# A change to a kernel

A Trainium2 kernel in Tile for eight cores. Each change is traced through the code before it is run; then its result is given, and at the end why.

## The inputs

From the reference program:

~~~python
kernel_name = 'mk_prb_d1_jaxref_r8_a50ee6'
~~~

The reference program's inputs, by name, type and shape, before any split over the cores:

~~~text
L0_attn_x: bfloat16 [4, 512, 128]
L0_attn_ln1_g: bfloat16 [128]
L0_attn_ln1_b: bfloat16 [128]
L0_attn_ln2_g: bfloat16 [128]
L0_attn_ln2_b: bfloat16 [128]
L0_attn_W_qkv: bfloat16 [128, 384]
L0_attn_W_O: bfloat16 [128, 128]
L0_attn_b_O: bfloat16 [128]
L0_attn_W_ug: bfloat16 [128, 256]
L0_attn_b_ug: bfloat16 [256]
L0_attn_B_w: bfloat16 [128, 128]
L0_attn_A: bfloat16 [128]
L0_attn_C_w: bfloat16 [128, 128]
L0_attn_mlp_W1: bfloat16 [128, 512]
L0_attn_mlp_b1: bfloat16 [512]
L0_attn_mlp_W2: bfloat16 [512, 128]
L0_attn_mlp_b2: bfloat16 [128]
L0_ffn_router_ln_w: bfloat16 [128]
L0_ffn_router_ln_b: bfloat16 [128]
L0_ffn_router_w: bfloat16 [128, 8]
L0_ffn_router_b: bfloat16 [8]
L0_ffn_exp_ln_w: bfloat16 [8, 128]
L0_ffn_exp_ln_b: bfloat16 [8, 128]
L0_ffn_w1: bfloat16 [8, 128, 512]
L0_ffn_b1: bfloat16 [8, 512]
L0_ffn_w2: bfloat16 [8, 512, 128]
L0_ffn_b2: bfloat16 [8, 128]
L0_ffn_out_ln_w: bfloat16 [128]
L0_ffn_out_ln_b: bfloat16 [128]
~~~

## The kernel

This version passes the check below.

~~~python
import numpy as np
import ml_dtypes
import concourse.bass as bass
from concourse import mybir
A = mybir.ActivationFunctionType
ALU = mybir.AluOpType
AX = mybir.AxisListType
BF = mybir.dt.bfloat16
F32 = mybir.dt.float32
U32 = mybir.dt.uint32
ET = mybir.EngineType
EPS = 1e-5
NEG = -1.0e30
def input_shard_spec():
    return {"L0_attn_x": (("core_a", "core_b"), None, None)}
def _tables():
    c = np.arange(128)
    ident = np.eye(128, dtype=np.float32)
    qsel = (c[:, None] % 32 == c[None, :] % 32).astype(np.float32)
    hmask = ((c[:, None] // 8) % 4 == np.arange(4)[None, :]).astype(np.float32)
    iota = np.tile(np.arange(8, dtype=np.float32)[None, :], (128, 1))
    j = np.arange(512)
    sel = -(c[:, None] % 32 == 2 * (j[None, :] // 128) + (j[None, :] % 128) // 64).astype(np.float32)
    cst = np.concatenate([qsel, hmask, iota], axis=1)
    q = c[:, None] % 32
    kk = np.arange(64)[None, :]
    band = (kk > q) & (kk <= q + 32)
    m = np.where(band, 0.0, NEG).astype(np.float32)
    m0 = np.where(band & (kk >= 32), 0.0, NEG).astype(np.float32)
    dyn = np.zeros((2, 128, 1026), np.float32)
    for h in range(2):
        for b in range(8):
            dyn[h, :, b * 64:(b + 1) * 64] = m0 if (h == 0 and b == 0) else m
        dyn[h, :, 512] = float(h)
        dyn[h, 0:32, 514:1026] = dyn[h, 0:32, 0:512]
        dyn[h, 32:64, 514:1026] = sel[0:32]
    bf = ml_dtypes.bfloat16
    return ident.astype(bf), cst.astype(bf), dyn.astype(bf)
def kernel(tc, ins, outs):
    nc = tc.nc
    I = {k.replace("L0_", ""): v for k, v in ins.items()}
    out = outs[0]
    id_np, cst_np, dyn_np = _tables()
    id_d = nc.inline_tensor(id_np, name="id_tab")
    cst_d = nc.inline_tensor(cst_np, name="cst_tab")
    dyn_d = nc.inline_tensor(dyn_np, name="dyn_tab")
    PE, ACT, DVE, POOL, SP = nc.tensor, nc.scalar, nc.vector, nc.gpsimd, nc.sync
    with tc.sbuf_pool(name="sb", bufs=1) as sb, tc.psum_pool(name="ps", bufs=1) as ps, \
            tc.manual_schedule(engines={ET.PE, ET.Activation, ET.DVE, ET.Pool, ET.SP}):
        def T(shape, dt, name):
            return sb.tile(shape, dt, name=name)
        def bank(tag, bufs, shape=(128, 512), dt=F32, name=None):
            return ps.tile(list(shape), dt, tag=tag, bufs=bufs, name=name or tag)
        def vrow(k):
            return I[k].rearrange("(a d) -> a d", a=1)
        pid = SP.partition_id()
        half = pid % 2
        x0 = I["attn_x"][0]
        x_t = T([128, 4, 128], BF, "x_t")
        ident = T([128, 128], BF, "ident")
        rows1 = T([128, 128], BF, "rows1")
        rowsB = T([128, 128], BF, "rowsB")
        rowsC = T([128, 128], BF, "rowsC")
        b1r = T([128, 512], BF, "b1r")
        mb1r = T([128, 512], BF, "mb1r")
        epst = T([128, 6], F32, "epst")
        mx = [T([128, 32], BF, f"mx{g}") for g in range(4)]
        rq = [T([64, 128], BF, f"rq{g}") for g in range(4)]
        wide = T([128, 512], BF, "wide")
        cst = T([128, 140], BF, "cst")
        DVE.memset(wide[:], 0.0)
        DVE.memset(rows1[:], 0.0)
        DVE.memset(rowsB[:], 0.0)
        DVE.memset(epst[:, 0:1], EPS)
        DVE.memset(epst[:, 1:2], EPS * EPS)
        DVE.memset(epst[:, 2:4], -0.5)
        DVE.memset(epst[:, 4:5], float(np.log(2.0)))
        DVE.memset(rowsC[:], 0.0)
        DVE.memset(b1r[:], 0.0)
        DVE.memset(mb1r[:], 0.0)
        for g in range(4):
            DVE.memset(mx[g][:], 0.0)
        RB = dict(rlw=0, rlb=1, A=2, b_ug=3, ew=5, eb=13)
        RC = dict(ln2_g=0, ln2_b=1, b_O=2, mb2=3, rb=4)
        ACT.dma_start(out=x_t[:, 0:2, :], in_=x0[0:256, :].rearrange("(p a) d -> p a d", a=2))
        ACT.dma_start(out=ident[:], in_=id_d[:, :])
        ACT.dma_start(out=rows1[0:1, :], in_=vrow("attn_ln1_g"))
        ACT.preload_act_table_set("natural_log_exp_and_others")
        SP.dma_start(out=x_t[:, 2:4, :], in_=x0[bass.ds(half * 256, 256), :].rearrange("(p a) d -> p a d", a=2))
        SP.dma_start(out=rows1[1:2, :], in_=vrow("attn_ln1_b"))
        wqkv = T([128, 384], BF, "wqkv")
        SP.dma_start(out=wqkv[:], in_=I["attn_W_qkv"][:, :])
        SP.dma_start(out=cst[:], in_=cst_d[:, :])
        dyn = T([128, 1026], BF, "dyn")
        SP.dma_start(out=dyn[:], in_=dyn_d[bass.ds(half, 1), :, :].rearrange("a p f -> p (a f)"))
        POOL.dma_start(out=rowsB[0:1, :], in_=vrow("ffn_router_ln_w"))
        POOL.dma_start(out=rowsB[1:2, :], in_=vrow("ffn_router_ln_b"))
        POOL.dma_start(out=rowsB[5:13, :], in_=I["ffn_exp_ln_w"][:, :])
        POOL.dma_start(out=rowsB[13:21, :], in_=I["ffn_exp_ln_b"][:, :])
        POOL.dma_start(out=rowsB[2:3, :], in_=vrow("attn_A"))
        POOL.dma_start(out=rowsB[3:5, :], in_=I["attn_b_ug"].rearrange("(a d) -> a d", d=128))
        wug = T([128, 256], BF, "wug")
        SP.dma_start(out=wug[:], in_=I["attn_W_ug"][:, :])
        bw = T([128, 128], BF, "bw")
        SP.dma_start(out=bw[:], in_=I["attn_B_w"][:, :])
        rw_b = T([128, 8], BF, "rw_b")
        SP.dma_start(out=rw_b[:], in_=I["ffn_router_w"][:, :])
        SP.dma_start(out=b1r[0:8, :], in_=I["ffn_b1"][:, :])
        w1 = T([128, 8, 512], BF, "w1")
        w2 = T([128, 8, 4, 128], BF, "w2")
        w1v = I["ffn_w1"].rearrange("e h i -> h e i")
        w2v = I["ffn_w2"].rearrange("e (p c) h -> p e c h", c=4)
        def ldw1(e):
            SP.dma_start(out=w1[:, e:e + 2, :], in_=w1v[:, e:e + 2, :])
        def ldw2(e):
            SP.dma_start(out=w2[:, e:e + 2], in_=w2v[:, e:e + 2])
        ldw1(0)
        SP.dma_start(out=rowsC[4:5, 0:8], in_=vrow("ffn_router_b"))
        wo = T([128, 128], BF, "wo")
        SP.dma_start(out=wo[:], in_=I["attn_W_O"][:, :])
        cwc = T([128, 2, 128], BF, "cwc")
        SP.dma_start(out=cwc[:, 0, :], in_=I["attn_C_w"][:, :])
        SP.dma_start(out=rowsC[2:3, :], in_=vrow("attn_b_O"))
        ldw1(2)
        SP.dma_start(out=rowsC[0:1, :], in_=vrow("attn_ln2_g"))
        SP.dma_start(out=rowsC[1:2, :], in_=vrow("attn_ln2_b"))
        SP.dma_start(out=rowsC[3:4, :], in_=vrow("attn_mlp_b2"))
        ldw2(0)
        b2t = T([8, 128], BF, "b2t")
        SP.dma_start(out=b2t[:], in_=I["ffn_b2"][:, :])
        ldw1(4)
        SP.dma_start(out=mb1r[0:1, :], in_=vrow("attn_mlp_b1"))
        mw1 = T([128, 512], BF, "mw1")
        SP.dma_start(out=mw1[:], in_=I["attn_mlp_W1"][:, :])
        ldw2(2)
        mw2 = T([128, 4, 128], BF, "mw2")
        SP.dma_start(out=mw2[:], in_=I["attn_mlp_W2"].rearrange("(p c) h -> p c h", c=4))
        ldw1(6)
        ldw2(4)
        ldw2(6)
        owb = T([128, 2, 128], BF, "owb")
        SP.dma_start(out=owb[:, 0, :], in_=vrow("ffn_out_ln_w").to_broadcast([128, 128]))
        SP.dma_start(out=owb[:, 1, :], in_=vrow("ffn_out_ln_b").to_broadcast([128, 128]))
        va = T([128, 4, 16, 2, 9], BF, "va")
        st = T([128, 4, 6], F32, "st")
        mv = T([128, 4, 2], F32, "mv")
        rA = T([128, 4], F32, "rA")
        r1 = T([128, 2], F32, "r1")
        xhf = T([128, 2, 128], F32, "xhf")
        xhb = T([128, 2, 128], BF, "xhb")
        identf = T([128, 128], F32, "identf")
        POOL.tensor_copy(identf[:], ident[:])
        POOL.memset(va[:], 0.0)
        POOL.memset(va[0:64, :, :, 0, 8], 1.0)
        POOL.memset(va[64:128, :, :, 1, 8], 1.0)
        cf = T([128, 12], F32, "cf")
        POOL.tensor_copy(cf[:], cst[:, 128:140])
        hmask, iota = cf[:, 0:4], cf[:, 4:12]
        qsel = cst[:, 0:128]
        wdr = T([128, 128], BF, "wdr")
        rwf = T([128, 8], F32, "rwf")
        flag = T([128, 1], F32, "flag")
        def stats(h):
            for t in (2 * h, 2 * h + 1):
                DVE.bn_stats(st[:, t, :], x_t[:, t, :])
            for t in (2 * h, 2 * h + 1):
                DVE.bn_aggr(mv[:, t, :], st[:, t, :])
            lnv = T([128, 2], F32, f"lnv{h}")
            ACT.activation(lnv[:], mv[:, 2 * h:2 * h + 2, 1], A.Ln, scale=1.0 + EPS, bias=epst[:, 1:2])
            ACT.activation(rA[:, 2 * h:2 * h + 2], lnv[:], A.Exp, scale=-0.5)
        stats(0)
        stats(1)
        for t in (1, 0):
            DVE.tensor_scalar(xhb[:, t, :], x_t[:, t, :], mv[:, t, 0:1], rA[:, t:t + 1], op0=ALU.subtract, op1=ALU.mult)
        Sg = [bank("a", 4, (128, 512), F32, f"S{g}") for g in range(4)]
        for _ in range(9):
            PE.matmul(Sg[3][:], wide[:, 0:128], wide[:], start=True, stop=True)
        colp = bank("m", 2, (128, 128), BF, "colp")
        PE.transpose(colp[:], rows1[:], ident[:])
        cols1 = T([128, 2], F32, "cols1")
        xTp = bank("h", 2, (128, 2, 128), BF, "xTp")
        for t in (1, 0):
            PE.transpose(xTp[:, t, :], xhb[:, t, :], ident[:])
        xTo = bank("h", 2, (128, 2, 128), F32, "xTo")
        DVE.tensor_copy(cols1[:], colp[:, 0:2])
        for t in range(2):
            DVE.tensor_scalar(xhf[:, t, :], x_t[:, 2 + t, :], mv[:, 2 + t, 0:1], rA[:, 2 + t:3 + t], op0=ALU.subtract, op1=ALU.mult)
            PE.transpose(xTo[:, t, :], xhf[:, t, :], identf[:])
        xa = T([128, 512], BF, "xa")
        nat = lambda ap: ap.rearrange("p (q a) -> p a q", a=2)
        ACT.activation(nat(xa[:, 0:256]), xTp[:], A.Identity, scale=cols1[:, 0:1], bias=cols1[:, 1:2])
        DVE.tensor_scalar(nat(xa[:, 256:512]), xTo[:], cols1[:, 0:1], cols1[:, 1:2], op0=ALU.mult, op1=ALU.add)
        xhT = T([128, 256], BF, "xhT")
        ACT.copy(xhT[:], xTo[:].rearrange("p a q -> p (a q)"))
        for _ in range(2):
            PE.matmul(Sg[3][:], wide[:, 0:128], wide[:], start=True, stop=True)
        for g in range(4):
            POOL.tensor_copy(rq[g][0:32, :], qsel[0:32, :])
        POOL.tensor_tensor(wdr[:], bw[:], wug[:, 0:128], op=ALU.add)
        POOL.tensor_copy(flag[:], dyn[:, 512:513])
        POOL.tensor_copy(rwf[:], rw_b[:])
        def dummy(t, n):
            o = t[:].rearrange("p a b -> p (a b)") if len(t.shape) == 3 else t[:]
            for _ in range(n):
                PE.matmul(o, wide[:, 0:128], wide[:], start=True, stop=True)
        def col(name, j=0):
            return cols[:, RB[name] + j:RB[name] + j + 1]
        ib = lambda r: ident[:, r:r + 1].to_broadcast([128, 128])
        qp = bank("m", 2, (128, 256), F32, "qp")
        PE.matmul(qp[:], wqkv[:, 0:128], xa[:, 256:512], start=True, stop=True)
        kp = bank("m", 2, (128, 288), F32, "kp")
        PE.matmul(kp[:], wqkv[:, 128:256], xa[:, 224:512], start=True, stop=True)
        qeA = T([128, 4, 4, 32], BF, "qeA")
        qeB = T([128, 4, 4, 32], BF, "qeB")
        qv = qp[:].rearrange("p (b q) -> p b q", q=32)
        kT = T([128, 288], BF, "kT")
        for h4 in range(4):
            ACT.mul(qeA[:, :, h4, :], qv[:, 0:4], hmask[:, h4:h4 + 1])
        DVE.tensor_tensor(qeB[:], qv[:, 4:8].unsqueeze(2).to_broadcast([128, 4, 4, 32]), hmask.unsqueeze(1).unsqueeze(3).to_broadcast([128, 4, 4, 32]), op=ALU.mult)
        DVE.tensor_copy(kT[:], kp[:])
        def qe(gs, b):
            t = qeA if b < 4 else qeB
            return t[gs, b % 4, :, :].rearrange("p h q -> p (h q)")
        vp = bank("h", 2, (128, 4, 128), F32, "vp")
        for b in range(8):
            c0 = (b % 2) * 64
            PE.matmul(vp[c0:c0 + 64, b // 2, :], xa[:, 224 + 32 * b:288 + 32 * b], wqkv[:, 256:384], start=True, stop=True, tile_position=(0, c0))
        dummy(Sg[3], 2)
        for g in range(4):
            gs = slice(32 * g, 32 * g + 32)
            PE.matmul(Sg[g][:], qsel[gs, :], dyn[gs, 0:512], start=True, stop=False, tile_position=(32 * g, 0))
        for b in range(8):
            for g in range(4):
                gs = slice(32 * g, 32 * g + 32)
                PE.matmul(Sg[g][:, b * 64:(b + 1) * 64], qe(gs, b), kT[gs, b * 32:b * 32 + 64], start=False, stop=(b == 7), tile_position=(32 * g, 0))
        for i in range(2):
            rs = slice(64 * i, 64 * i + 64)
            ACT.copy(va[rs, :, :, i, 0:8], vp[rs, :, :].rearrange("p b (h d) -> p b h d", d=8))
        xes, hes = {}, {}
        def prep(e):
            xe = sb.tile([128, 256], BF, tag="xe", bufs=8, name=f"xe{e}")
            POOL.tensor_scalar(xe[:], xhT[:], col("ew", e), col("eb", e), op0=ALU.mult, op1=ALU.add)
            hes[e] = sb.tile([128, 4, 256], BF, tag="he", bufs=8, name=f"he{e}")
            xes[e] = xe
        def up(e, j, hp=None):
            if hp is None:
                hp = bank("h", 2, (128, 2, 256), F32, "hp")
            on_act = (2 * e + j) % 8 in (1, 3, 5, 6, 7)
            for c in range(2):
                cc = 2 * j + c
                if not on_act:
                    PE.matmul(hp[:, c, :], b1r[:, cc::4], ident[:, e:e + 1].to_broadcast([128, 256]), start=True, stop=False)
                PE.matmul(hp[:, c, :], w1[:, e, cc::4], xes[e][:], start=on_act, stop=True)
            if on_act:
                for c in range(2):
                    cc = 2 * j + c
                    ACT.activation(hes[e][:, cc, :], hp[:, c, :], A.Gelu, bias=b1c[:, cc, e:e + 1])
            else:
                ACT.activation(hes[e][:, 2 * j:2 * j + 2, :], hp[:], A.Gelu)
        pT = T([128, 4, 4, 128], BF, "pT")
        Tg, mxps = [], []
        def st_a(g):
            gs = slice(32 * g, 32 * g + 32)
            Tg.append(bank("a", 4, (128, 4, 128), F32, f"ST{g}"))
            for b in range(8):
                c0 = (b % 2) * 64
                PE.matmul(Tg[g][c0:c0 + 64, b // 2, :], kT[gs, b * 32:b * 32 + 64], qe(gs, b), start=(b < 2), stop=False, tile_position=(32 * g, c0))
            mxp = bank("m", 2, (128, 128), F32, f"mxp{g}")
            PE.matmul(mxp[32:64, :], mx[g][:], ident[:], start=True, stop=True, tile_position=(0, 32))
            ACT.copy(rq[g][32:64, :], mxp[32:64, :])
        def st_b(g):
            for p in range(4):
                PE.matmul(Tg[g][:, p, :], dyn[0:64, 514 + p * 128:642 + p * 128], rq[g][:], start=False, stop=(p == 3), tile_position=(0, 0))
            ACT.activation(pT[:, g, :, :], Tg[g][:], A.Exp, scale=float(8 ** -0.5))
        ovs = []
        def pv(g):
            if not ovs:
                ovs.append(bank("a", 4, (128, 16, 2, 9), F32, "ov"))
            for h4 in range(4):
                for p in range(4):
                    h = 4 * g + h4
                    PE.matmul(ovs[0][32 * p:32 * p + 32, h], pT[:, g, p, h4 * 32:h4 * 32 + 32], va[:, p, h], start=True, stop=True, tile_position=(0, 32 * p))
        for g in range(4):
            DVE.tensor_reduce(mx[g][:, 0:8], Sg[g][:].rearrange("p (b k) -> p b k", k=64), axis=AX.X, op=ALU.max)
            if g == 0:
                colBp = bank("h", 2, (128, 128), BF, "colBp")
                PE.transpose(colBp[:], rowsB[:], ident[:])
                cols = T([128, 21], F32, "cols")
                DVE.tensor_copy(cols[:], colBp[:, 0:21])
                dp = bank("m", 2, (128, 512), F32, "dp")
                PE.matmul(dp[:], wdr[:], xa[:], start=True, stop=True)
                dr = T([128, 512], F32, "dr")
                ACT.activation(dr[:], dp[:], A.Identity, bias=col("b_ug"))
                hp00 = bank("h", 2, (128, 2, 256), F32, "hp00")
                prep(0)
            if g == 1:
                xr = T([128, 256], F32, "xr")
                DVE.tensor_scalar(xr[:], xTo[:].rearrange("p a q -> p (a q)"), col("rlw"), col("rlb"), op0=ALU.mult, op1=ALU.add)
                prep(1)
            st_a(g)
            dummy(hp00, 1)
            if g:
                st_b(g - 1)
        sT0 = T([128, 256], F32, "sT0")
        s0 = T([128, 1], F32, "s0")
        sT = T([128, 256], BF, "sT")
        DVE.tensor_tensor_scan(sT0[:], col("A").to_broadcast([128, 256]), dr[:, 0:256], 0.0, op0=ALU.mult, op1=ALU.add)
        DVE.tensor_scalar(s0[:], sT0[:, 255:256], flag[:], None, op0=ALU.mult)
        DVE.tensor_tensor_scan(sT[:], col("A").to_broadcast([128, 256]), dr[:, 256:512], s0[:], op0=ALU.mult, op1=ALU.add)
        POOL.tensor_scalar(cwc[:, 1, :], cwc[:, 0, :], -1.0, None, op0=ALU.mult)
        up(0, 0, hp00)
        pv(0)
        st_b(3)
        pv(1)
        pv(2)
        lnv1 = T([128, 2], F32, "lnv1")
        ACT.activation(lnv1[:], mv[:, 2:4, 1], A.Ln, scale=1.0, bias=epst[:, 0:1])
        ACT.activation(r1[:], lnv1[:], A.Exp, scale=-0.5, bias=epst[:, 4:5])
        ACT.preload_act_table_set("gelu_and_others")
        gp = bank("m", 2, (128, 2, 128), F32, "gp")
        for t in range(2):
            PE.matmul(gp[:, t, :], xa[:, 256 + t:512:2], wug[:, 128:256], start=True, stop=False)
            PE.matmul(gp[:, t, :], ib(RB["b_ug"] + 1), rowsB[:], start=False, stop=True)
        th = T([128, 2, 128], F32, "th")
        ACT.activation(th[:], gp[:], A.Tanh, scale=0.5)
        pv(3)
        b1p = bank("m", 2, (128, 4, 8), F32, "b1p")
        for c in range(4):
            PE.matmul(b1p[:, c, :], b1r[:, c::4], ident[:, 0:8], start=True, stop=True)
        b1c = T([128, 4, 8], F32, "b1c")
        lp = bank("m", 2, (128, 2, 8), F32, "lp")
        for t in range(2):
            PE.matmul(lp[:, t, :], xr[:, t * 128:(t + 1) * 128], rwf[:], start=True, stop=False)
            PE.matmul(lp[:, t, :], ib(RC["rb"]), rowsC[:, 0:8], start=False, stop=True)
        xn2 = T([128, 2, 128], BF, "xn2")
        for t in range(2):
            DVE.tensor_scalar(xn2[:, t, :], x_t[:, 2 + t, :], mv[:, 2 + t, 0:1], r1[:, t:t + 1], op0=ALU.subtract, op1=ALU.mult)
        DVE.tensor_copy(b1c[:], b1p[:])
        ov = ovs[0]
        rec = T([128, 16, 2], F32, "rec")
        DVE.reciprocal(rec[:], ov[:, :, :, 8])
        ob = T([128, 2, 128], BF, "ob")
        pm = [bank("a", 4, (128, 2, 128), F32, f"pm{t}") for t in range(2)]
        for t in range(2):
            PE.matmul(pm[t][:].rearrange("p a d -> p (a d)"), sT[:, t::2], cwc[:].rearrange("p a d -> p (a d)"), start=True, stop=False)
            PE.matmul(pm[t][:], ib(RC["b_O"]), rowsC[:].unsqueeze(1).to_broadcast([128, 2, 128]), start=False, stop=False)
            PE.matmul(pm[t][:, 0, :], ident[:], xn2[:, t, :], start=False, stop=False)
        oTp = bank("m", 2, (128, 256), BF, "oTp")
        for t in range(2):
            DVE.tensor_tensor(ob[:, t, :].rearrange("p (h d) -> p h d", d=8), ov[:, :, t, 0:8], rec[:, :, t].unsqueeze(2).to_broadcast([128, 16, 8]), op=ALU.mult)
            PE.transpose(oTp[:, t * 128:(t + 1) * 128], ob[:, t, :], ident[:])
        oT = T([128, 256], BF, "oT")
        DVE.tensor_copy(oT[:].rearrange("p (c b q) -> p b c q", b=2, q=32), oTp[:].rearrange("p (b c q) -> p b c q", b=2, q=32))
        up(0, 1)
        for t in range(2):
            PE.matmul(pm[t][:], oT[:, t::2], wo[:].unsqueeze(1).to_broadcast([128, 2, 128]), start=False, stop=True)
        for e in range(2, 8):
            prep(e)
        up(1, 0)
        x1 = T([128, 2, 128], F32, "x1")
        st2 = T([128, 2, 6], F32, "st2")
        mv2 = T([128, 2, 2], F32, "mv2")
        rr2 = T([128, 2], F32, "rr2")
        for t in range(2):
            DVE.tensor_tensor(x1[:, t, :], pm[t][:, 1, :], th[:, t, :], op=ALU.mult)
            DVE.tensor_tensor(x1[:, t, :], pm[t][:, 0, :], x1[:, t, :], op=ALU.add)
            DVE.bn_stats(st2[:, t, :], x1[:, t, :])
            DVE.bn_aggr(mv2[:, t, :], st2[:, t, :])
            DVE.tensor_scalar(rr2[:, t:t + 1], mv2[:, t, 1:2], 4.0 * EPS, None, op0=ALU.add)
            POOL.tensor_tensor(rr2[:, t:t + 1], rr2[:, t:t + 1], epst[:, 2:3], op=ALU.pow)
        colCp = bank("m", 2, (128, 128), BF, "colCp")
        PE.transpose(colCp[:], rowsC[:], ident[:])
        colC = T([128, 2], F32, "colC")
        DVE.tensor_copy(colC[:], colCp[:, 0:2])
        lg = T([128, 2, 8], F32, "lg")
        DVE.tensor_copy(lg[:], lp[:])
        up(1, 1)
        up(2, 0)
        hb = T([128, 2, 128], BF, "hb")
        hTp = bank("m", 2, (128, 256), BF, "hTp")
        for t in range(2):
            DVE.tensor_scalar(hb[:, t, :], x1[:, t, :], mv2[:, t, 0:1], rr2[:, t:t + 1], op0=ALU.subtract, op1=ALU.mult)
            PE.transpose(hTp[:, t * 128:(t + 1) * 128], hb[:, t, :], ident[:])
        up(2, 1)
        hT = T([128, 256], BF, "hT")
        DVE.tensor_scalar(hT[:], hTp[:], colC[:, 0:1], colC[:, 1:2], op0=ALU.mult, op1=ALU.add)
        m8 = T([128, 2, 8], F32, "m8")
        i8 = T([128, 2, 8], U32, "i8")
        for t in range(2):
            DVE.max(m8[:, t, :], lg[:, t, :])
        for t in range(2):
            DVE.max_index(i8[:, t, :], m8[:, t, :], lg[:, t, :])
        dm = T([128, 2], F32, "dm")
        DVE.tensor_tensor(dm[:], m8[:, :, 0], m8[:, :, 1], op=ALU.subtract)
        idf = T([128, 2, 2], F32, "idf")
        DVE.tensor_copy(idf[:], i8[:, :, 0:2])
        tg = T([128, 2], F32, "tg")
        ACT.activation(tg[:], dm[:], A.Tanh, scale=0.5)
        up(3, 0)
        gw = T([128, 2, 2], F32, "gw")
        DVE.tensor_scalar(gw[:, :, 0], tg[:], 0.5, 0.5, op0=ALU.mult, op1=ALU.add)
        DVE.tensor_scalar(gw[:, :, 1], tg[:], -0.5, 0.5, op0=ALU.mult, op1=ALU.add)
        oh = T([128, 2, 2, 8], F32, "oh")
        gate = T([128, 2, 8], F32, "gate")
        for t in range(2):
            for k in range(2):
                DVE.tensor_scalar(oh[:, t, k, :], iota, idf[:, t, k:k + 1], gw[:, t, k:k + 1], op0=ALU.is_equal, op1=ALU.mult)
        DVE.tensor_tensor(gate[:], oh[:, :, 0, :], oh[:, :, 1, :], op=ALU.add)
        gateb = T([128, 2, 8], BF, "gateb")
        DVE.tensor_copy(gateb[:], gate[:])
        mh = T([128, 4, 256], BF, "mh")
        def mlp_up(j):
            hp = bank("h", 2, (128, 2, 256), F32, "mhp")
            for c in range(2):
                cc = 2 * j + c
                PE.matmul(hp[:, c, :], mb1r[:, cc::4], ident[:, 0:1].to_broadcast([128, 256]), start=True, stop=False)
                PE.matmul(hp[:, c, :], mw1[:, cc::4], hT[:], start=False, stop=True)
            ACT.activation(mh[:, 2 * j:2 * j + 2, :], hp[:], A.Gelu)
        acc = T([128, 2, 128], F32, "acc")
        def down(e):
            eo = bank("m", 2, (128, 2, 128), F32, "eo")
            for t in range(2):
                for c in range(4):
                    PE.matmul(eo[:, t, :], hes[e][:, c, t * 128:(t + 1) * 128], w2[:, e, c, :], start=(c == 0), stop=(c == 3))
            for t in range(2):
                DVE.scalar_tensor_tensor(acc[:, t, :], eo[:, t, :], gate[:, t, e:e + 1], acc[:, t, :], op0=ALU.mult, op1=ALU.add)
        mlp_up(0)
        gTp = bank("m", 2, (8, 256), BF, "gTp")
        for t in range(2):
            PE.transpose(gTp[:, t * 128:(t + 1) * 128], gateb[:, t, :], ident[:])
        gT = T([8, 256], BF, "gT")
        DVE.tensor_copy(gT[:], gTp[:])
        mlp_up(1)
        bp = bank("m", 2, (128, 2, 128), F32, "bp")
        for t in range(2):
            PE.matmul(bp[:, t, :], gT[:, t * 128:(t + 1) * 128], b2t[:], start=True, stop=True)
        DVE.tensor_copy(acc[:], bp[:])
        up(3, 1)
        down(0)
        up(4, 0)
        mo = bank("a", 4, (128, 2, 128), F32, "mo")
        for t in range(2):
            for c in range(4):
                PE.matmul(mo[:, t, :], mh[:, c, t * 128:(t + 1) * 128], mw2[:, c, :], start=(c == 0), stop=False)
            PE.matmul(mo[:, t, :], ib(RC["mb2"]), rowsC[:], start=False, stop=True)
        up(4, 1)
        xx1 = T([128, 2, 128], F32, "xx1")
        s3 = T([128, 2, 128], F32, "s3")
        xob = T([128, 2, 128], F32, "xob")
        obf = owb[:, 1, :].unsqueeze(1).to_broadcast([128, 2, 128])
        POOL.tensor_tensor(xob[:], x_t[:, 2:4, :], obf, op=ALU.add)
        DVE.scalar_tensor_tensor(xx1[:], x1[:], 0.5, xob[:], op0=ALU.mult, op1=ALU.add)
        DVE.tensor_tensor(s3[:], mo[:], xx1[:], op=ALU.add)
        up(5, 0)
        down(1)
        up(5, 1)
        down(2)
        up(6, 0)
        down(3)
        up(6, 1)
        down(4)
        up(7, 0)
        down(5)
        up(7, 1)
        down(6)
        down(7)
        st3 = T([128, 2, 6], F32, "st3")
        mv3 = T([128, 2, 2], F32, "mv3")
        rr3 = T([128, 2], F32, "rr3")
        f = T([128, 2, 128], F32, "f")
        fin = T([128, 2, 128], BF, "fin")
        for t in range(2):
            DVE.bn_stats(st3[:, t, :], acc[:, t, :])
            DVE.bn_aggr(mv3[:, t, :], st3[:, t, :])
            DVE.tensor_scalar(rr3[:, t:t + 1], mv3[:, t, 1:2], EPS, None, op0=ALU.add)
            POOL.tensor_tensor(rr3[:, t:t + 1], rr3[:, t:t + 1], epst[:, 2:3], op=ALU.pow)
        for t in range(2):
            DVE.scalar_tensor_tensor(f[:, t, :], acc[:, t, :], mv3[:, t, 0:1], owb[:, 0, :], op0=ALU.subtract, op1=ALU.mult)
        for t in range(2):
            DVE.scalar_tensor_tensor(fin[:, t, :], f[:, t, :], rr3[:, t:t + 1], s3[:, t, :], op0=ALU.mult, op1=ALU.add)
        every = T([128, 8, 256], BF, "every")
        with tc.collective(replica_groups=[list(range(8))], shared_outs=[every[:]], sems=1) as cc:
            (recv,) = cc.sems
            inc = cc.remote_dma_broadcast_einops(every[:], fin[:].rearrange("p a d -> p (a d)"), remote_sem=recv, repeat="R p f -> S p R f")
            cc.wait_inc(recv, inc, acquire=[every[:]])
        ov_ = out.rearrange("b (h p a) d -> p (b h) (a d)", h=2, a=2)
        SP.dma_start(out=ov_[:, 0:4], in_=every[:, 0:4])
        ACT.dma_start(out=ov_[:, 4:8], in_=every[:, 4:8])
~~~

## The check

Each version is built for the chip and then run in the instruction-level simulator with its race detector on. The run must end, and the outputs must be finite and agree with the reference within bounds. A version can fail by a data race, a semaphore race, a deadlock, NaN or inf, wrong values, a read of memory that it has not written, or a refusal by the build. The simulator fills memory that was never written with NaN and refuses most reads of bytes that still belong to an earlier tile. Tile gives a tile its slot at its first write; tiles of one tag take their slots in the order in which the code first writes them, while other ready work may be reordered; a deadlock over slots is found when the kernel is built.

## Change 1, to the kernel above

~~~diff
--- before.py
+++ after.py
@@ -151,10 +151,10 @@
         identf = T([128, 128], F32, "identf")
         POOL.tensor_copy(identf[:], ident[:])
         POOL.memset(va[:], 0.0)
+        cf = T([128, 12], F32, "cf")
+        POOL.tensor_copy(cf[:], cst[:, 128:140])
         POOL.memset(va[0:64, :, :, 0, 8], 1.0)
         POOL.memset(va[64:128, :, :, 1, 8], 1.0)
-        cf = T([128, 12], F32, "cf")
-        POOL.tensor_copy(cf[:], cst[:, 128:140])
         hmask, iota = cf[:, 0:4], cf[:, 4:12]
         qsel = cst[:, 0:128]
         wdr = T([128, 128], BF, "wdr")
@@ -186,12 +186,15 @@
         for t in range(2):
             DVE.tensor_scalar(xhf[:, t, :], x_t[:, 2 + t, :], mv[:, 2 + t, 0:1], rA[:, 2 + t:3 + t], op0=ALU.subtract, op1=ALU.mult)
             PE.transpose(xTo[:, t, :], xhf[:, t, :], identf[:])
+        colBp = bank("m", 2, (128, 128), BF, "colBp")
+        PE.transpose(colBp[:], rowsB[:], ident[:])
+        cols = T([128, 21], F32, "cols")
+        DVE.tensor_copy(cols[:], colBp[:, 0:21])
         xa = T([128, 512], BF, "xa")
         nat = lambda ap: ap.rearrange("p (q a) -> p a q", a=2)
         ACT.activation(nat(xa[:, 0:256]), xTp[:], A.Identity, scale=cols1[:, 0:1], bias=cols1[:, 1:2])
         DVE.tensor_scalar(nat(xa[:, 256:512]), xTo[:], cols1[:, 0:1], cols1[:, 1:2], op0=ALU.mult, op1=ALU.add)
         xhT = T([128, 256], BF, "xhT")
-        ACT.copy(xhT[:], xTo[:].rearrange("p a q -> p (a q)"))
         for _ in range(2):
             PE.matmul(Sg[3][:], wide[:, 0:128], wide[:], start=True, stop=True)
         for g in range(4):
@@ -206,26 +209,22 @@
         def col(name, j=0):
             return cols[:, RB[name] + j:RB[name] + j + 1]
         ib = lambda r: ident[:, r:r + 1].to_broadcast([128, 128])
-        qp = bank("m", 2, (128, 256), F32, "qp")
-        PE.matmul(qp[:], wqkv[:, 0:128], xa[:, 256:512], start=True, stop=True)
-        kp = bank("m", 2, (128, 288), F32, "kp")
+        qps = [bank("m", 2, (128, 4, 32), F32, f"qp{i}") for i in range(2)]
+        for i in range(2):
+            PE.matmul(qps[i][:].rearrange("p b q -> p (b q)"), wqkv[:, 0:128], xa[:, 256 + 128 * i:384 + 128 * i], start=True, stop=True)
+        kp = bank("h", 2, (128, 288), F32, "kp")
         PE.matmul(kp[:], wqkv[:, 128:256], xa[:, 224:512], start=True, stop=True)
         qeA = T([128, 4, 4, 32], BF, "qeA")
         qeB = T([128, 4, 4, 32], BF, "qeB")
-        qv = qp[:].rearrange("p (b q) -> p b q", q=32)
         kT = T([128, 288], BF, "kT")
         for h4 in range(4):
-            ACT.mul(qeA[:, :, h4, :], qv[:, 0:4], hmask[:, h4:h4 + 1])
-        DVE.tensor_tensor(qeB[:], qv[:, 4:8].unsqueeze(2).to_broadcast([128, 4, 4, 32]), hmask.unsqueeze(1).unsqueeze(3).to_broadcast([128, 4, 4, 32]), op=ALU.mult)
+            ACT.mul(qeA[:, :, h4, :], qps[0][:], hmask[:, h4:h4 + 1])
+        DVE.tensor_tensor(qeB[:], qps[1][:].unsqueeze(2).to_broadcast([128, 4, 4, 32]), hmask.unsqueeze(1).unsqueeze(3).to_broadcast([128, 4, 4, 32]), op=ALU.mult)
         DVE.tensor_copy(kT[:], kp[:])
         def qe(gs, b):
             t = qeA if b < 4 else qeB
             return t[gs, b % 4, :, :].rearrange("p h q -> p (h q)")
-        vp = bank("h", 2, (128, 4, 128), F32, "vp")
-        for b in range(8):
-            c0 = (b % 2) * 64
-            PE.matmul(vp[c0:c0 + 64, b // 2, :], xa[:, 224 + 32 * b:288 + 32 * b], wqkv[:, 256:384], start=True, stop=True, tile_position=(0, c0))
-        dummy(Sg[3], 2)
+        dummy(Sg[3], 3)
         for g in range(4):
             gs = slice(32 * g, 32 * g + 32)
             PE.matmul(Sg[g][:], qsel[gs, :], dyn[gs, 0:512], start=True, stop=False, tile_position=(32 * g, 0))
@@ -233,7 +232,18 @@
             for g in range(4):
                 gs = slice(32 * g, 32 * g + 32)
                 PE.matmul(Sg[g][:, b * 64:(b + 1) * 64], qe(gs, b), kT[gs, b * 32:b * 32 + 64], start=False, stop=(b == 7), tile_position=(32 * g, 0))
-        for i in range(2):
+        ACT.copy(xhT[:], xTo[:].rearrange("p a q -> p (a q)"))
+        xr = T([128, 256], F32, "xr")
+        ACT.activation(xr[:], xTo[:].rearrange("p a q -> p (a q)"), A.Identity, scale=col("rlw"), bias=col("rlb"))
+        dp = bank("m", 2, (128, 512), F32, "dp")
+        PE.matmul(dp[:], wdr[:], xa[:], start=True, stop=True)
+        dr = T([128, 512], F32, "dr")
+        ACT.activation(dr[:], dp[:], A.Identity, bias=col("b_ug"))
+        vp = bank("h", 2, (128, 4, 128), F32, "vp")
+        for b in range(8):
+            c0 = (b % 2) * 64
+            PE.matmul(vp[c0:c0 + 64, b // 2, :], xa[:, 224 + 32 * b:288 + 32 * b], wqkv[:, 256:384], start=True, stop=True, tile_position=(0, c0))
+        def va_copy(i):
             rs = slice(64 * i, 64 * i + 64)
             ACT.copy(va[rs, :, :, i, 0:8], vp[rs, :, :].rearrange("p b (h d) -> p b h d", d=8))
         xes, hes = {}, {}
@@ -242,21 +252,30 @@
             POOL.tensor_scalar(xe[:], xhT[:], col("ew", e), col("eb", e), op0=ALU.mult, op1=ALU.add)
             hes[e] = sb.tile([128, 4, 256], BF, tag="he", bufs=8, name=f"he{e}")
             xes[e] = xe
-        def up(e, j, hp=None):
+        hps = {}
+        def on_act(e, j):
+            return (2 * e + j) % 8 in (1, 3, 5, 6, 7)
+        def up_pe(e, j, hp=None):
             if hp is None:
                 hp = bank("h", 2, (128, 2, 256), F32, "hp")
-            on_act = (2 * e + j) % 8 in (1, 3, 5, 6, 7)
+            hps[e, j] = hp
+            oa = on_act(e, j)
             for c in range(2):
                 cc = 2 * j + c
-                if not on_act:
+                if not oa:
                     PE.matmul(hp[:, c, :], b1r[:, cc::4], ident[:, e:e + 1].to_broadcast([128, 256]), start=True, stop=False)
-                PE.matmul(hp[:, c, :], w1[:, e, cc::4], xes[e][:], start=on_act, stop=True)
-            if on_act:
+                PE.matmul(hp[:, c, :], w1[:, e, cc::4], xes[e][:], start=oa, stop=True)
+        def up_act(e, j):
+            hp = hps[e, j]
+            if on_act(e, j):
                 for c in range(2):
                     cc = 2 * j + c
                     ACT.activation(hes[e][:, cc, :], hp[:, c, :], A.Gelu, bias=b1c[:, cc, e:e + 1])
             else:
                 ACT.activation(hes[e][:, 2 * j:2 * j + 2, :], hp[:], A.Gelu)
+        def up(e, j):
+            up_pe(e, j)
+            up_act(e, j)
         pT = T([128, 4, 4, 128], BF, "pT")
         Tg, mxps = [], []
         def st_a(g):
@@ -280,58 +299,81 @@
                 for p in range(4):
                     h = 4 * g + h4
                     PE.matmul(ovs[0][32 * p:32 * p + 32, h], pT[:, g, p, h4 * 32:h4 * 32 + 32], va[:, p, h], start=True, stop=True, tile_position=(0, 32 * p))
+        lnv1 = T([128, 2], F32, "lnv1")
+        ACT.activation(lnv1[:], mv[:, 2:4, 1], A.Ln, scale=1.0, bias=epst[:, 0:1])
+        ACT.activation(r1[:], lnv1[:], A.Exp, scale=-0.5, bias=epst[:, 4:5])
+        va_copy(0)
         for g in range(4):
             DVE.tensor_reduce(mx[g][:, 0:8], Sg[g][:].rearrange("p (b k) -> p b k", k=64), axis=AX.X, op=ALU.max)
-            if g == 0:
-                colBp = bank("h", 2, (128, 128), BF, "colBp")
-                PE.transpose(colBp[:], rowsB[:], ident[:])
-                cols = T([128, 21], F32, "cols")
-                DVE.tensor_copy(cols[:], colBp[:, 0:21])
-                dp = bank("m", 2, (128, 512), F32, "dp")
-                PE.matmul(dp[:], wdr[:], xa[:], start=True, stop=True)
-                dr = T([128, 512], F32, "dr")
-                ACT.activation(dr[:], dp[:], A.Identity, bias=col("b_ug"))
-                hp00 = bank("h", 2, (128, 2, 256), F32, "hp00")
-                prep(0)
-            if g == 1:
-                xr = T([128, 256], F32, "xr")
-                DVE.tensor_scalar(xr[:], xTo[:].rearrange("p a q -> p (a q)"), col("rlw"), col("rlb"), op0=ALU.mult, op1=ALU.add)
-                prep(1)
-            st_a(g)
-            dummy(hp00, 1)
-            if g:
-                st_b(g - 1)
+        for e in range(3):
+            prep(e)
+        POOL.tensor_scalar(cwc[:, 1, :], cwc[:, 0, :], -1.0, None, op0=ALU.mult)
+        prep(3)
+        st_a(0)
+        va_copy(1)
+        st_a(1)
+        st_b(0)
+        st_a(2)
+        st_b(1)
+        hp00 = bank("h", 2, (128, 2, 256), F32, "hp00")
+        up_pe(0, 0, hp00)
+        st_a(3)
+        st_b(2)
+        pv(0)
+        st_b(3)
+        ACT.preload_act_table_set("gelu_and_others")
         sT0 = T([128, 256], F32, "sT0")
         s0 = T([128, 1], F32, "s0")
         sT = T([128, 256], BF, "sT")
         DVE.tensor_tensor_scan(sT0[:], col("A").to_broadcast([128, 256]), dr[:, 0:256], 0.0, op0=ALU.mult, op1=ALU.add)
         DVE.tensor_scalar(s0[:], sT0[:, 255:256], flag[:], None, op0=ALU.mult)
         DVE.tensor_tensor_scan(sT[:], col("A").to_broadcast([128, 256]), dr[:, 256:512], s0[:], op0=ALU.mult, op1=ALU.add)
-        POOL.tensor_scalar(cwc[:, 1, :], cwc[:, 0, :], -1.0, None, op0=ALU.mult)
-        up(0, 0, hp00)
-        pv(0)
-        st_b(3)
-        pv(1)
-        pv(2)
-        lnv1 = T([128, 2], F32, "lnv1")
-        ACT.activation(lnv1[:], mv[:, 2:4, 1], A.Ln, scale=1.0, bias=epst[:, 0:1])
-        ACT.activation(r1[:], lnv1[:], A.Exp, scale=-0.5, bias=epst[:, 4:5])
-        ACT.preload_act_table_set("gelu_and_others")
+        lp = bank("m", 2, (128, 2, 8), F32, "lp")
+        PE.matmul(lp[:], ib(RC["rb"]), rowsC[:, 0:8].unsqueeze(1).to_broadcast([128, 2, 8]), start=True, stop=False)
+        for t in range(2):
+            PE.matmul(lp[:, t, :], xr[:, t * 128:(t + 1) * 128], rwf[:], start=False, stop=(t == 1))
         gp = bank("m", 2, (128, 2, 128), F32, "gp")
         for t in range(2):
             PE.matmul(gp[:, t, :], xa[:, 256 + t:512:2], wug[:, 128:256], start=True, stop=False)
             PE.matmul(gp[:, t, :], ib(RB["b_ug"] + 1), rowsB[:], start=False, stop=True)
         th = T([128, 2, 128], F32, "th")
-        ACT.activation(th[:], gp[:], A.Tanh, scale=0.5)
-        pv(3)
+        pv(1)
+        pv(2)
+        lg = T([128, 2, 8], F32, "lg")
+        DVE.tensor_copy(lg[:], lp[:])
         b1p = bank("m", 2, (128, 4, 8), F32, "b1p")
         for c in range(4):
             PE.matmul(b1p[:, c, :], b1r[:, c::4], ident[:, 0:8], start=True, stop=True)
         b1c = T([128, 4, 8], F32, "b1c")
-        lp = bank("m", 2, (128, 2, 8), F32, "lp")
-        for t in range(2):
-            PE.matmul(lp[:, t, :], xr[:, t * 128:(t + 1) * 128], rwf[:], start=True, stop=False)
-            PE.matmul(lp[:, t, :], ib(RC["rb"]), rowsC[:, 0:8], start=False, stop=True)
+        pv(3)
+        up_pe(0, 1)
+        m8 = T([128, 2, 8], F32, "m8")
+        i8 = T([128, 2, 8], U32, "i8")
+        for t in range(2):
+            DVE.max(m8[:, t, :], lg[:, t, :])
+        for t in range(2):
+            DVE.max_index(i8[:, t, :], m8[:, t, :], lg[:, t, :])
+        dm = T([128, 2], F32, "dm")
+        POOL.tensor_tensor(dm[:], m8[:, :, 0], m8[:, :, 1], op=ALU.subtract)
+        idf = T([128, 2, 2], F32, "idf")
+        POOL.tensor_copy(idf[:], i8[:, :, 0:2])
+        tg = T([128, 2], F32, "tg")
+        ACT.activation(th[:], gp[:], A.Tanh, scale=0.5)
+        ACT.activation(tg[:], dm[:], A.Tanh, scale=0.5)
+        up_act(0, 0)
+        up_act(0, 1)
+        gw = T([128, 2, 2], F32, "gw")
+        POOL.tensor_scalar(gw[:, :, 0], tg[:], 0.5, 0.5, op0=ALU.mult, op1=ALU.add)
+        POOL.tensor_scalar(gw[:, :, 1], tg[:], -0.5, 0.5, op0=ALU.mult, op1=ALU.add)
+        oh = T([128, 2, 2, 8], F32, "oh")
+        gate = T([128, 2, 8], F32, "gate")
+        for t in range(2):
+            for k in range(2):
+                POOL.tensor_scalar(oh[:, t, k, :], iota, idf[:, t, k:k + 1], gw[:, t, k:k + 1], op0=ALU.is_equal, op1=ALU.mult)
+        POOL.tensor_tensor(gate[:], oh[:, :, 0, :], oh[:, :, 1, :], op=ALU.add)
+        gateb = T([128, 2, 8], BF, "gateb")
+        POOL.tensor_copy(gateb[:], gate[:])
+        prep(4)
         xn2 = T([128, 2, 128], BF, "xn2")
         for t in range(2):
             DVE.tensor_scalar(xn2[:, t, :], x_t[:, 2 + t, :], mv[:, 2 + t, 0:1], r1[:, t:t + 1], op0=ALU.subtract, op1=ALU.mult)
@@ -351,11 +393,8 @@
             PE.transpose(oTp[:, t * 128:(t + 1) * 128], ob[:, t, :], ident[:])
         oT = T([128, 256], BF, "oT")
         DVE.tensor_copy(oT[:].rearrange("p (c b q) -> p b c q", b=2, q=32), oTp[:].rearrange("p (b c q) -> p b c q", b=2, q=32))
-        up(0, 1)
         for t in range(2):
             PE.matmul(pm[t][:], oT[:, t::2], wo[:].unsqueeze(1).to_broadcast([128, 2, 128]), start=False, stop=True)
-        for e in range(2, 8):
-            prep(e)
         up(1, 0)
         x1 = T([128, 2, 128], F32, "x1")
         st2 = T([128, 2, 6], F32, "st2")
@@ -372,8 +411,8 @@
         PE.transpose(colCp[:], rowsC[:], ident[:])
         colC = T([128, 2], F32, "colC")
         DVE.tensor_copy(colC[:], colCp[:, 0:2])
-        lg = T([128, 2, 8], F32, "lg")
-        DVE.tensor_copy(lg[:], lp[:])
+        for e in range(5, 8):
+            prep(e)
         up(1, 1)
         up(2, 0)
         hb = T([128, 2, 128], BF, "hb")
@@ -384,30 +423,7 @@
         up(2, 1)
         hT = T([128, 256], BF, "hT")
         DVE.tensor_scalar(hT[:], hTp[:], colC[:, 0:1], colC[:, 1:2], op0=ALU.mult, op1=ALU.add)
-        m8 = T([128, 2, 8], F32, "m8")
-        i8 = T([128, 2, 8], U32, "i8")
-        for t in range(2):
-            DVE.max(m8[:, t, :], lg[:, t, :])
-        for t in range(2):
-            DVE.max_index(i8[:, t, :], m8[:, t, :], lg[:, t, :])
-        dm = T([128, 2], F32, "dm")
-        DVE.tensor_tensor(dm[:], m8[:, :, 0], m8[:, :, 1], op=ALU.subtract)
-        idf = T([128, 2, 2], F32, "idf")
-        DVE.tensor_copy(idf[:], i8[:, :, 0:2])
-        tg = T([128, 2], F32, "tg")
-        ACT.activation(tg[:], dm[:], A.Tanh, scale=0.5)
         up(3, 0)
-        gw = T([128, 2, 2], F32, "gw")
-        DVE.tensor_scalar(gw[:, :, 0], tg[:], 0.5, 0.5, op0=ALU.mult, op1=ALU.add)
-        DVE.tensor_scalar(gw[:, :, 1], tg[:], -0.5, 0.5, op0=ALU.mult, op1=ALU.add)
-        oh = T([128, 2, 2, 8], F32, "oh")
-        gate = T([128, 2, 8], F32, "gate")
-        for t in range(2):
-            for k in range(2):
-                DVE.tensor_scalar(oh[:, t, k, :], iota, idf[:, t, k:k + 1], gw[:, t, k:k + 1], op0=ALU.is_equal, op1=ALU.mult)
-        DVE.tensor_tensor(gate[:], oh[:, :, 0, :], oh[:, :, 1, :], op=ALU.add)
-        gateb = T([128, 2, 8], BF, "gateb")
-        DVE.tensor_copy(gateb[:], gate[:])
         mh = T([128, 4, 256], BF, "mh")
         def mlp_up(j):
             hp = bank("h", 2, (128, 2, 256), F32, "mhp")
~~~

### Trace

1. Hunks, in order.
 a. `cf` copy moves ahead of two `va` memsets on POOL.
 b. `colBp` moves from tag "h" to tag "m", with `cols`, ahead of `xa`; the `xhT` copy leaves.
 c. `qp` splits into `qps[0]`, `qps[1]` (tag "m"); `kp` moves to tag "h"; `vp` leaves.
 d. After the score matmuls: `xhT`, `xr` on ACT, `dp`/`dr`, `vp`, and `va_copy(i)` as a function.
 e. `up` splits into `up_pe` and `up_act`, with dict `hps`.
 f. The g loop is unrolled; `lnv1`/`r1` go earlier; `lp` becomes one group; `lg`, `m8`, `i8`, `dm`, `idf`, `tg`, `gw`, `oh`, `gate` go earlier, several onto POOL; `up_act(0, 0)` and `up_act(0, 1)` are issued there.
 g. The old `up(0, 1)`, prep loop, `lg` and router blocks are removed; `prep(5..7)` is placed after `colC`.

2. Tag "h", two slots. First writes: xTp, xTo, kp, vp, hp00, hp(0,1), hp(1,0). kp needs xTp freed: its reader is the ACT `xa` activation, already issued. vp needs kp or xTo freed: kp is read by `DVE.tensor_copy(kT[:], kp[:])`, xTo by DVE `xa`, then ACT `xhT` and ACT `xr`. `xr` needs `cols`, which DVE copies from `colBp`, transposed earlier on PE. hp00 takes the slot left by the other of the two. hp(0,1) needs vp freed, by `va_copy(1)`, issued on ACT before `st_a(1)`. hp(1,0) needs hp00 freed, by `up_act(0, 0)`. ACT reaches that after `th` and `tg`; `tg` hangs on `dm`, `m8`, `lg`, `lp`, and PE wrote `lp` long before hp(1,0). No cycle here.

3. Tag "m", two slots. First writes: colp, colBp, qp0, qp1, dp, mxp0..mxp3, lp, gp, b1p, oTp. qp0 needs colp freed (`cols1` copy), qp1 needs colBp freed (`cols` copy). dp needs a qp freed: the four `ACT.mul` or the DVE `qeB`; both need `cf`, copied on POOL from a DMA-filled tile. mxp2 needs mxp0 freed by the ACT copy into `rq[0]`, ahead of `st_b(0)`. b1p needs lp or gp freed; `DVE.tensor_copy(lg[:], lp[:])` does that and depends only on earlier DVE scans and PE. The chain moves forward.

4. Tag "a", four slots: S0..S3, ST0..ST3, ov, pm0, pm1, mo. ST0 needs S0 reduced; all four reductions now precede `st_a(0)`. `pv(0)` first writes ov after `st_b(2)` on PE; ST0 is released by the exp in `st_b(0)`. pm0 and pm1 follow exps of later ST tiles. Closed.

5. The new `lp` group: one matmul with `start=True` covers both [8] blocks, then t=0 and t=1 accumulate with `start=False`. The Trainium skill says a first matmul clears the bits over the whole 2 KiB bank and sets those of its own columns, so each later matmul adds over a written column. `rowsC[:, 0:8].unsqueeze(1).to_broadcast([128, 2, 8])` is a repeated moving operand as already used for `pm`. The sum is the same as before.

6. New POOL operands: `dm` from `m8`, `idf` from `i8`, `gw` from `tg`, `oh` from `iota`, `idf` and `gw`, `gate` from `oh`, `gateb` from `gate`. All are SBUF, so the ban on GpSimd touching PSUM does not bite. `idf` reads U32 values below 8, exact in fp32.

7. Moved readers: `prep(0..3)` read `xhT` (ACT, step 1d, earlier) and `cols` (DVE, earlier). `up_pe(0, 0, hp00)` and `up_pe(0, 1)` read `xes[0]` from `prep(0)`; `up(1, 0)` reads `xes[1]`. `r1` is written before `xn2`. `pv` reads `va` after both `va_copy` calls. All have writers ahead in the code.

8. Now `up_act(0, 1)`. `on_act(0, 1)` is (0+1) % 8 = 1, which is in (1, 3, 5, 6, 7), so the branch taken is `ACT.activation(hes[e][:, cc, :], hp[:, c, :], A.Gelu, bias=b1c[:, cc, e:e + 1])` with cc = 2 and 3, e = 0. Who writes `b1c` before this? The hunk shows `b1c = T([128, 4, 8], F32, "b1c")` after the `b1p` matmuls, which only names the tile. Then come `pv(3)`, `up_pe(0, 1)`, the router lines, `up_act(0, 0)`, `up_act(0, 1)`, `gw`, `oh`, `gate`, `prep(4)` and `xn2`.

9. The only write is `DVE.tensor_copy(b1c[:], b1p[:])`. In the base it stands just after the `xn2` loop and before `ov = ovs[0]`. The hunk ends inside the `xn2` loop and the next begins at the `oTp` transpose, so the line is untouched and remains after `xn2`. In the base, `up(0, 1)` stood after `oT`, later than the copy, so the bias was written by then. In the new code the call moved above it.

10. Could the scheduler repair the order? Dependencies come from access order in the code: the ACT read is traced first with no earlier writer, and the later DVE write only waits for the read. Nothing makes ACT wait for DVE. `up_act(0, 0)` has index 0, takes the other branch and does not read `b1c`, so only the second call is affected. The tile has bufs=1 and its own tag, and has no written byte at that point; Tile would not even have given it a slot before its first write.

11. Could this show as a slot cycle instead? The DVE copy waits on `up_act(0, 1)`, which waits on hp(0,1) from PE; PE reaches that without needing `b1c`. b1p stays held until the copy, and oTp can take gp's slot, freed by `th`. So no cycle among printed waits. If a read of the unwritten bytes were let through, the simulator's NaN fill would reach `hes[0]` and then `acc`, but the read comes first.

12. Weighing: tags, banks, operands and the other moved reads close. The one fault is certain on every schedule: `bias=b1c[:, 2:4, 0]` is read ahead of the sole writer of `b1c`. The forecast is a read of never-written memory, with NaN as the less likely label and a refusal or deadlock at build as a smaller possibility.

Verdict before the run: it reads memory that it has not written, or goes out of bounds (chance of passing: 3 in 100).

### Result

The version read memory that it had not written, or went out of bounds.

~~~text
concourse.bass_interp.WorkerFailure: Worker process crashed during simulation: 1 (exit code 1), 2 (exit code 1), 3 (exit code 1), 4 (exit code 1), 5 (exit code 1), 6 (exit code 1), 7 (exit code 1), 8 (exit code 1)
Worker 1 raised RuntimeError: Attempt to read data for sbuf tensor b1c_503 (id: 75) accessed memory that's uninitialized
(The other workers' errors are in this exception's `raised`, and on stderr.)
~~~

## Trying a fix

Steps 8 and 9 found this fault. `b1c_503`, reported by worker 1, is the bias of `up_act(0, 1)`, now ahead of its sole writer `DVE.tensor_copy(b1c[:], b1p[:])`. The repair issues that copy right after `b1p` is filled, keeping the early gelu.

~~~diff
--- before.py
+++ after.py
@@ -346,4 +346,5 @@
             PE.matmul(b1p[:, c, :], b1r[:, c::4], ident[:, 0:8], start=True, stop=True)
         b1c = T([128, 4, 8], F32, "b1c")
+        DVE.tensor_copy(b1c[:], b1p[:])
         pv(3)
         up_pe(0, 1)
@@ -378,5 +379,4 @@
         for t in range(2):
             DVE.tensor_scalar(xn2[:, t, :], x_t[:, 2 + t, :], mv[:, 2 + t, 0:1], r1[:, t:t + 1], op0=ALU.subtract, op1=ALU.mult)
-        DVE.tensor_copy(b1c[:], b1p[:])
         ov = ovs[0]
         rec = T([128, 16, 2], F32, "rec")
~~~

The copy now precedes every read of `b1c`. On DVE it sits between `lg` and `m8` and waits for the `b1p` matmuls, which need `lp` freed by `lg` and pT from earlier exps; neither needs `m8`, so no cycle arises. It adds no tile or bank. Releasing `b1p` earlier only helps `oTp`. The remaining risk is a hidden fault in the moved router work on POOL or in the merged `lp` group; both traced clean. Chance of passing: 88 in 100.

The patched version passed the check.

The pass confirms that the unwritten bias was the only fault the check met, and that the copy's new place closes no cycle; the patched version was not run on a chip. The patch cures the fault and keeps the early `up_act(0, 1)`. It gives up a little freedom: on DVE, `m8` now stands behind a copy that waits for the `b1p` matmuls. Moving `up_act(0, 1)` behind the old copy would make this gelu wait for a copy that stands after `xn2` on DVE.

## Why change 1 failed

The deciding rule, that a read of unwritten memory is refused, is the check's. Before the change, `up(0, 1)` stood after the `oT` copy, and so after the write of its bias.

On a chip (not run) the activations would take whatever bytes lie there as bias, since the copy, traced later, waits for that read; that follows from the code, so a chip would be harmed too.

The trace in hindsight. Steps 8 and 9 decided it: the branch of the moved call was computed, then the place of the writer was looked up. The result settles step 12's doubt between an unwritten read, NaN, and a refusal or deadlock at build.

The patched version keeps the tag order traced in steps 2 to 4, and its pass agrees with their finding of no slot cycle. It agrees as well with steps 5 to 7 on the merged `lp` group, the work moved to POOL and the other moved readers.

To carry over. When a consumer is split off and issued earlier, evaluate its branch condition for each moved call and check that every operand of that branch, bias included, has its writer earlier in the code; naming a tile writes nothing.
